# Causal masking and score matmuls of the attention, recast as 64×64 quadrants with a masked quadrant that is written once

A Trainium2 kernel in raw Bass, reviewed for correctness before it was run.

## The reference

~~~python
import numpy as np
import jax
import jax.numpy as jnp
def _softmax(x, axis=-1):
    return jax.nn.softmax(x, axis=axis)
def _gelu(x):
    return jax.nn.gelu(x, approximate=True)
def _silu(x):
    return jax.nn.silu(x)
def _sigmoid(x):
    return jax.nn.sigmoid(x)
def _layernorm(x, axis=-1, eps=1e-05):
    m = jnp.mean(x, axis=axis, keepdims=True)
    v = jnp.var(x, axis=axis, keepdims=True)
    return (x - m) / jnp.sqrt(v + eps)
def _scatter_add(tgt, idx, src, axis=0):
    return tgt.at[idx].add(src)
def _segment_sum(src, seg, n):
    return jax.ops.segment_sum(src, seg, n)
kernel_name = 'mk_decoder_preln_d1_seqx_r8_6743ec'
def setup_inputs(seed: int=0):
    np.random.seed(seed)
    _w = jnp.asarray
    def _rec_inputs():
        import jax
        import jax.numpy as jnp
        _rk = jax.random.key(seed)
        x = 0.0003765 + 1 * jax.random.normal(jax.random.fold_in(_rk, 1), (8, 128, 256), jnp.float32)
        _lenS = 128 - jax.random.randint(jax.random.fold_in(_rk, 7), (8,), 0, max(1, 128 // 4) + 1, jnp.int32)
        _lenS2 = 128 - jax.random.randint(jax.random.fold_in(_rk, 8), (8,), 0, max(1, 128 // 4) + 1, jnp.int32)
        _ctx_2048P = jax.random.normal(jax.random.fold_in(_rk, 11), (8, 16, 256), jnp.float32)
        _ctx_2048c = jax.random.dirichlet(jax.random.fold_in(_rk, 511), 0.3 * jnp.ones((16,), jnp.float32), (8, 128))
        _ctx_2048t = jnp.einsum('bsk,bkd->bsd', _ctx_2048c, _ctx_2048P)
        _ctx_2048t = _ctx_2048t * jax.lax.rsqrt(jnp.mean(jnp.square(_ctx_2048t)) + 1e-12) * 0.953939
        ctx_2048 = -0.000292821 + 1.00034 * (_ctx_2048t + 0.3 * jax.random.normal(jax.random.fold_in(_rk, 611), (8, 128, 256), jnp.float32))
        return (x, ctx_2048)
    x, ctx_2048 = _rec_inputs()
    def _L0_attn_setup():
        import jax, jax.numpy as jnp
        import numpy as np
        HEADS = 16
        key = jax.random.key(seed)
        ks = jax.random.split(key, 5)
        B, T, D = (2, 256, 256)
        s = 0.02
        return {'x': jax.random.normal(ks[0], (B, T, D), dtype=jnp.float32), 'Wq': jax.random.normal(ks[1], (D, D), dtype=jnp.float32) * s, 'Wk': jax.random.normal(ks[2], (D, D), dtype=jnp.float32) * s, 'Wv': jax.random.normal(ks[3], (D, D), dtype=jnp.float32) * s, 'Wo': jax.random.normal(ks[4], (D, D), dtype=jnp.float32) * s}
    _L0_attn_all = _L0_attn_setup()
    _L0_attn_in = {k: v for k, v in _L0_attn_all.items() if k in ('Wq', 'Wk', 'Wv', 'Wo')}
    del _L0_attn_all
    def _L0_xattn_setup():
        import jax, jax.numpy as jnp
        import numpy as np
        key = jax.random.key(seed)
        k1, k2, k3, k4, k5 = jax.random.split(key, 5)
        B, D_MODEL, L = (2, 128, 256)
        HEAD_DIM = 8
        H = D_MODEL // HEAD_DIM
        return {'k': jax.random.normal(k1, (B, D_MODEL, L), dtype=jnp.float32), 'v': jax.random.normal(k2, (B, D_MODEL, L), dtype=jnp.float32), 'q': jax.random.normal(k3, (B, D_MODEL, L), dtype=jnp.float32), 'ssm_kernel': jax.random.normal(k4, (H, L), dtype=jnp.float32), 'D': jax.random.normal(k5, (H,), dtype=jnp.float32), 'head_dim': HEAD_DIM}
    _L0_xattn_all = _L0_xattn_setup()
    _L0_xattn_in = {k: v for k, v in _L0_xattn_all.items() if k in ('ssm_kernel', 'D')}
    del _L0_xattn_all
    def _L0_ffn_setup():
        import jax, jax.numpy as jnp
        import numpy as np
        BLOCK_SIZE = 32
        HIDDEN_SIZE = 256
        MLP_DIM = 2048
        NVFP4_LUT = jnp.array([0.0, 0.5, 1.0, 1.5, 2.0, 3.0, 4.0, 6.0, 0.0, -0.5, -1.0, -1.5, -2.0, -3.0, -4.0, -6.0], dtype=jnp.float32)
        def dequant_nvfp4(W_packed, scales, block=BLOCK_SIZE):
            N = W_packed.shape[0]
            low = W_packed & 15
            high = W_packed >> 4 & 15
            idx = jnp.stack([low, high], axis=-1).reshape(N, -1)
            vals = NVFP4_LUT[idx]
            K = vals.shape[1]
            vals = vals.reshape(N, K // block, block) * scales[:, :, None]
            return vals.reshape(N, K)
        key = jax.random.key(seed)
        ks = jax.random.split(key, 7)
        x = jax.random.normal(ks[0], (4, 32, HIDDEN_SIZE), dtype=jnp.float32)
        gate_W_packed = jax.random.randint(ks[1], (MLP_DIM, HIDDEN_SIZE // 2), 0, 32, dtype=jnp.int32)
        gate_scales = jax.random.uniform(ks[2], (MLP_DIM, HIDDEN_SIZE // BLOCK_SIZE), dtype=jnp.float32) * 0.1 + 0.001
        up_W_packed = jax.random.randint(ks[3], (MLP_DIM, HIDDEN_SIZE // 2), 0, 32, dtype=jnp.int32)
        up_scales = jax.random.uniform(ks[4], (MLP_DIM, HIDDEN_SIZE // BLOCK_SIZE), dtype=jnp.float32) * 0.1 + 0.001
        down_W_packed = jax.random.randint(ks[5], (HIDDEN_SIZE, MLP_DIM // 2), 0, 32, dtype=jnp.int32)
        down_scales = jax.random.uniform(ks[6], (HIDDEN_SIZE, MLP_DIM // BLOCK_SIZE), dtype=jnp.float32) * 0.1 + 0.001
        return {'x': x, 'gate_W_packed': gate_W_packed, 'gate_scales': gate_scales, 'up_W_packed': up_W_packed, 'up_scales': up_scales, 'down_W_packed': down_W_packed, 'down_scales': down_scales}
    _L0_ffn_all = _L0_ffn_setup()
    _L0_ffn_in = {k: v for k, v in _L0_ffn_all.items() if k in ('gate_W_packed', 'gate_scales', 'up_W_packed', 'up_scales', 'down_W_packed', 'down_scales')}
    del _L0_ffn_all
    return {'x': x, 'ctx_2048': ctx_2048, 'L0_attn_Wq': _L0_attn_in['Wq'], 'L0_attn_Wk': _L0_attn_in['Wk'], 'L0_attn_Wv': _L0_attn_in['Wv'], 'L0_attn_Wo': _L0_attn_in['Wo'], 'L0_xattn_ssm_kernel': _L0_xattn_in['ssm_kernel'], 'L0_xattn_D': _L0_xattn_in['D'], 'L0_ffn_gate_W_packed': _L0_ffn_in['gate_W_packed'], 'L0_ffn_gate_scales': _L0_ffn_in['gate_scales'], 'L0_ffn_up_W_packed': _L0_ffn_in['up_W_packed'], 'L0_ffn_up_scales': _L0_ffn_in['up_scales'], 'L0_ffn_down_W_packed': _L0_ffn_in['down_W_packed'], 'L0_ffn_down_scales': _L0_ffn_in['down_scales']}
def reference(x, ctx_2048, L0_attn_Wq, L0_attn_Wk, L0_attn_Wv, L0_attn_Wo, L0_xattn_ssm_kernel, L0_xattn_D, L0_ffn_gate_W_packed, L0_ffn_gate_scales, L0_ffn_up_W_packed, L0_ffn_up_scales, L0_ffn_down_W_packed, L0_ffn_down_scales):
    import jax
    import jax.numpy as jnp
    def _L0_attn_ref(x, Wq, Wk, Wv, Wo):
        import jax, jax.numpy as jnp
        import numpy as np
        HEADS = 16
        B, T, _ = x.shape
        H = HEADS
        Dh = Wq.shape[1] // H
        q = (x @ Wq).reshape(B, T, H, Dh)
        k = (x @ Wk).reshape(B, T, H, Dh)
        v = (x @ Wv).reshape(B, T, H, Dh)
        scores = jnp.einsum('bthd,bshd->bhts', q, k)
        mask = jnp.tril(jnp.ones((T, T), dtype=scores.dtype))
        scores = scores * mask
        attn = jax.nn.softmax(scores / T ** 0.5, axis=-1)
        out = jnp.einsum('bhts,bshd->bthd', attn, v).reshape(B, T, H * Dh)
        return out @ Wo
    def _L0_xattn_ref(k, v, q, ssm_kernel, D, head_dim):
        import jax, jax.numpy as jnp
        import numpy as np
        B, HD, L = k.shape
        H = HD // head_dim
        fft_size = 2 * L
        k_ = k.reshape(B, H, head_dim, L)
        v_ = v.reshape(B, H, head_dim, L)
        q_ = q.reshape(B, H, head_dim, L)
        kv = jnp.einsum('bhil,bhjl->bijhl', k_, v_)
        kv_f = jnp.fft.rfft(kv, n=fft_size)
        kernel_f = jnp.fft.rfft(ssm_kernel, n=fft_size)
        y = jnp.fft.irfft(kv_f * kernel_f, n=fft_size)[..., :L]
        out = y + kv * D[None, None, None, :, None]
        out = jnp.einsum('bijhl,bhil->bjhl', out, q_)
        out = jnp.transpose(out, (0, 2, 1, 3)).reshape(B, H * head_dim, L)
        return out.astype(k.dtype)
    def _L0_ffn_ref(x, gate_W_packed, gate_scales, up_W_packed, up_scales, down_W_packed, down_scales):
        import jax, jax.numpy as jnp
        import numpy as np
        BLOCK_SIZE = 32
        HIDDEN_SIZE = 256
        MLP_DIM = 2048
        NVFP4_LUT = jnp.array([0.0, 0.5, 1.0, 1.5, 2.0, 3.0, 4.0, 6.0, 0.0, -0.5, -1.0, -1.5, -2.0, -3.0, -4.0, -6.0], dtype=jnp.float32)
        def dequant_nvfp4(W_packed, scales, block=BLOCK_SIZE):
            N = W_packed.shape[0]
            low = W_packed & 15
            high = W_packed >> 4 & 15
            idx = jnp.stack([low, high], axis=-1).reshape(N, -1)
            vals = NVFP4_LUT[idx]
            K = vals.shape[1]
            vals = vals.reshape(N, K // block, block) * scales[:, :, None]
            return vals.reshape(N, K)
        B, S, H = x.shape
        xt = x.reshape(B * S, H)
        Wg = dequant_nvfp4(gate_W_packed, gate_scales)
        Wu = dequant_nvfp4(up_W_packed, up_scales)
        Wd = dequant_nvfp4(down_W_packed, down_scales)
        gate = jnp.einsum('th,nh->tn', xt, Wg)
        up = jnp.einsum('th,nh->tn', xt, Wu)
        gelu = jnp.tanh(0.7978845608028654 * (gate + 0.044715 * gate ** 3)) * gate * 0.5 + gate * 0.5
        inter = gelu * up
        out = jnp.einsum('tn,hn->th', inter, Wd)
        return out.reshape(B, S, H)
    x = x + _L0_attn_ref(_layernorm(x, axis=-1), L0_attn_Wq, L0_attn_Wk, L0_attn_Wv, L0_attn_Wo)
    x = x + _L0_xattn_ref(ctx_2048, ctx_2048, _layernorm(x, axis=-1), L0_xattn_ssm_kernel, L0_xattn_D, 8)
    x = x + _L0_ffn_ref(_layernorm(x, axis=-1), L0_ffn_gate_W_packed, L0_ffn_gate_scales, L0_ffn_up_W_packed, L0_ffn_up_scales, L0_ffn_down_W_packed, L0_ffn_down_scales)
    return x
_drawn_inputs = setup_inputs
def setup_inputs(seed=0):
    import zlib
    import numpy as np
    out = dict(_drawn_inputs(seed))
    spreads = {}
    factors = {'L0_attn_Wq': 8.0, 'L0_attn_Wk': 8.0, 'L0_attn_Wv': 3.317, 'L0_attn_Wo': 3.328}
    for name, (base, spread) in spreads.items():
        noise = np.random.default_rng([zlib.crc32(name.encode()), seed]).standard_normal(out[name].shape)
        drawn = base * np.exp(spread * noise) if base else spread * noise
        out[name] = jnp.asarray(drawn.astype(out[name].dtype))
    for name, factor in factors.items():
        out[name] = (out[name] * factor).astype(out[name].dtype)
    return out
~~~

## The kernel before

This version passed the check below.

Parts that the change does not touch are left out, as marked.

~~~python
from contextlib import ExitStack
import concourse.bass as bass
from concourse import mybir
F32, F16, BF16, I32 = mybir.dt.float32, mybir.dt.float16, mybir.dt.bfloat16, mybir.dt.int32
F8, U8 = mybir.dt.float8e4, mybir.dt.uint8
ACT = mybir.ActivationFunctionType
ALU = mybir.AluOpType
AX = mybir.AxisListType
P = 128
B = 8
D = 256
CHUNKS = D // P
H = 16
DH = D // H
HD = 8
NPAIR = 5
NSLOT = 8
DIAG = 11
YROW = 52
MLP = 2048
STEPS = MLP // D
UNITS = STEPS * 4
RW = 4
HALF = 512
EPS = 1e-5
SCALE = 1.0 / 128 ** 0.5
NEG = -1.0e30
W_GAIN = 16.0
MAX_GAIN = 8.0
DECODE_GAIN = 2.0 ** 6 * W_GAIN
UP_SCALE = 1.0 / W_GAIN
def build(nc, x_d, ctx_d, wqkv_d, wo_d, ker_d, skip_d, gu_scale_d, down_scale_d, codes_d, out_d):
    scr = nc.dram_tensor("qk_scratch", (2, 2, 2, DH, H, HALF), F16, kind="Internal").ap()
    ctx = ExitStack()
    with ctx:
        def sb(name, shape, dt=F32):
            return ctx.enter_context(nc.sbuf_tensor(name, shape, dt))
        def sem(name):
            return ctx.enter_context(nc.semaphore(name))
        def view(ap, dims, offset=0):
            return bass.AP(ap.tensor, ap.offset + offset, [list(ap.ap[0])] + [list(d) for d in dims])
        X = sb("X", [P, B, D])
        XN = sb("XN", [P, B, D])
# ... lines 44 to 52 left out
        KVR = 4
        KV = arena[:, 3072:5632].rearrange("p (r m n) -> p r m n", r=KVR, m=2)
        T = arena[:, 5632:9728].rearrange("p (h l) -> p h l", h=H)
        Z = arena[:, 0:4096].rearrange("p (r n) -> p r n", r=2)
# ... lines 57 to 59 left out
        SOON = 2
        def codes(j):
            return (spare[:, 0:768] if j < SOON else arena[:, 5632 + 768 * (j % 2):6400 + 768 * (j % 2)]).bitcast(I32)
        def scales(j):
            return spare[:, 768:1536] if j < SOON else arena[:, 7168 + 768 * (j % 2):7936 + 768 * (j % 2)]
        def bits(j):
            return (xh32[:, 0:384] if j < SOON else arena[:, 8704:9088]).bitcast(I32)
        def bits2(j):
            return (xl32[:, 0:768] if j < SOON else arena[:, 4608:5376]).bitcast(I32)
        Wa = sb("Wa", [P, 4, 2, 768], F16)
        Wb = sb("Wb", [P, 4, 2, 768], F16)
        Wh = [Wa[:, 0], Wa[:, 1], Wb[:, 0], Wb[:, 1]]
        Wl = [Wa[:, 2], Wa[:, 3], Wb[:, 2], Wb[:, 3]]
        wqkv32 = Wb[:, :, :, :].rearrange("p a b c -> p (a b c)").bitcast(F32)[:, 0:1536].rearrange(
            "p (c w n) -> p c w n", c=CHUNKS, w=3)
        QK = sb("QK", [P, 2, 2, H // 2, HALF], F16)
        late = QK[:, 0].rearrange("p a b c -> p (a b c)").bitcast(F32)
        VR = 4
        val = late[:, 0:2048].rearrange("p (r t) -> p r t", r=VR)
        IR = 4
        ih = late[:, 2048:3072].bitcast(F16).rearrange("p (r t) -> p r t", r=IR)
        il = late[:, 3072:4096].bitcast(F16).rearrange("p (r t) -> p r t", r=IR)
        vaug = sb("vaug", [P, B, H, DH + 1])
        PR = 4
        PT = sb("PT", [P, PR, 4, P])
        pvs = sb("pvs", [P, 2, 512])
        nat_a = Wa[:, :, :, :].rearrange("p a b c -> p (a b c)")
        nat = [[(nat_a[:, 4096 * g + 2048 * k:4096 * g + 2048 * k + 2048] if 2 * g + k < 3 else
                 pvs[:, :, :].rearrange("p a b -> p (a b)").bitcast(F16)).rearrange(
                     "p (m s t) -> p m s t", m=2, s=2) for k in range(2)] for g in range(2)]
        tail = sb("tail", [P, H, DH + 1])
        num = sb("num", [P, H, DH + 1])
        minus = num[0:2, :, :].rearrange("p h d -> p (h d)").bitcast(F16)[:, 0:HALF]
        rec = sb("rec", [P, H])
        o_sb = sb("o_sb", [P, 2, D])
        oT = sb("oT", [P, 2, CHUNKS, P])
        qx = sb("qx", [P, 2, 2 * H, 16])
        R = sb("R", [P, 2, 2 * H, HD])
        stats = sb("stats", [P, B, 6])
        mv = sb("mv", [P, B, 2])
        veps = sb("veps", [P, B])
        shift = sb("shift", [P, B])
        rstd = sb("rstd", [P, B])
        nhalf = sb("nhalf", [P, B])
        eps = sb("eps", [P, 1])
        mx = sb("mx", [P, 2, H])
        ms = sb("ms", [P, 2, H])
        mp = sb("mp", [P, 2, 2 * H], F16)
        mT = sb("mT", [2 * H, 2, P], F16)
        em = sb("em", [P, 4, H])
        ident = sb("ident", [P, P])
        anti = sb("anti", [P, P])
        identb = sb("identb", [P, P], BF16)
        identh = sb("identh", [P, P], F16)
        later = sb("later", [P, P])
        swapb = sb("swapb", [P, P], BF16)
        nextb = sb("nextb", [P, P], BF16)
        prevb = sb("prevb", [P, P], BF16)
        above = sb("above", [P, 65], BF16)
        below = sb("below", [P, 65], BF16)
        guard = sb("guard", [P, 1])
        skip = sb("skip", [P, H])
        psum = ctx.enter_context(nc.psum_tensor("bank", [P, 8, 512], F32))
        bank = [psum[:, i, :] for i in range(8)]
        s_x = [sem(f"s_xin{pr}") for pr in range(4)]
        s_w = [sem(f"s_w{c}") for c in "qkvo"]
        s_skip = sem("s_skip")
        s_ctx = [sem(f"s_ctx{g}") for g in range(2)]
        s_toep = [sem(f"s_toep{g}") for g in range(2)]
        s_const = sem("s_const")
        s_zero = sem("s_zero")
        s_st = [sem(f"s_st{n}") for n in range(3)]
        s_mv = [sem(f"s_mv{n}") for n in range(3)]
        s_rstd = [sem(f"s_rstd{n}") for n in range(3)]
        s_veps = [sem(f"s_veps{n}") for n in range(3)]
        s_xn = [sem(f"s_xn{n}") for n in range(3)]
        s_xt = sem("s_xt")
        s_xth, s_xtl = sem("s_xth"), sem("s_xtl")
        s_wh, s_wl = sem("s_wh"), sem("s_wl")
        s_qk = sem("s_qk")
        s_qkh, s_qkl = sem("s_qkh"), sem("s_qkl")
        s_scr = [sem(f"s_scr{i}") for i in range(4)]
        s_pack = [[sem(f"s_pack{g}{k}") for k in range(2)] for g in range(2)]
        s_v, s_vs = sem("s_v"), sem("s_vs")
        s_tdiag = sem("s_tdiag")
        s_kv = [sem("s_kv0"), sem("s_kv1")]
        s_y, s_ys = [sem(f"s_y{c}") for c in range(2)], [sem(f"s_ys{c}") for c in range(2)]
        s_s, s_max = sem("s_s"), sem("s_max")
        s_mch = sem("s_mch")
        s_em = sem("s_em")
        s_mpt = sem("s_mpt")
        s_mt = sem("s_mt")
        s_ms, s_mhi = sem("s_ms"), sem("s_mhi")
        s_rows = [sem(f"s_rows{r}") for r in range(2)]
        s_minus = sem("s_minus")
        s_stt = sem("s_stt")
        s_exp, s_pv = sem("s_exp"), sem("s_pv")
        s_pvs, s_tok, s_suf = sem("s_pvs"), sem("s_tok"), sem("s_suf")
        s_och = sem("s_och")
        s_ot, s_ott, s_proj, s_x1 = sem("s_ot"), sem("s_ott"), sem("s_proj"), sem("s_x1")
        s_qt, s_qx, s_z, s_r = sem("s_qt"), sem("s_qx"), sem("s_z"), sem("s_r")
# ... lines 161 to 171 left out
        CONV_EARLY = 8
        EARLY = 4
        DECODE_AHEAD = 7
        WARM = (18, 4, 6)
        ORDER = ([(j, n, g) for g in range(2) for j in range(EARLY) for n in range(2)]
                 + [(j, n, g) for j in range(EARLY, STEPS) for n in range(2) for g in range(2)])
        last_of = {j: u for u, (j, _, _) in enumerate(ORDER)}
        def late_decode(u, at):
            j, rest = divmod(u - at + DECODE_AHEAD, 4)
            return [j] if rest == 0 and EARLY <= j < STEPS else []
        def lo_done(u):
            return (s_ilv, u + 1) if u < 2 * EARLY - 1 else (s_il, u - 2 * EARLY + 2)
        def conv_bank(h, lc):
            return bank[2 + (2 * h + lc) % 4] if h < CONV_EARLY else bank[6 + lc]
        def head_group(g):
            return g % 2, [4 * (g // 2) + j for j in range(4)]
        def load_codes(q, j):
            r = j % 2
            if j == 0:
                q.wait_ge(s_xt, 4)
            if j == SOON:
                for lc in range(2):
                    q.wait_ge(s_y[lc], H)
            before = j - 1 if j < SOON else j - 2
            if before >= 0:
                q.wait_ge(s_w32, 2 * (before + 1))
# ... lines 198 to 205 left out
        def _(sp):
# ... lines 207 to 227 left out
            for g in range(2):
                for par in range(2):
                    sp.dma_start(QK[64 * par + 48:64 * par + 50, g, 1],
                                 view(minus, [[0, H // 2], [1, HALF]])).then_inc(s_minus, 16)
            for g in range(2):
# ... lines 233 to 240 left out
                for k in range(2):
                    sp.wait_ge(s_scr[2 * g + k], 64)
                    for par in range(2):
                        for first, parts, row in ((0, 2, 0), (0, 1, 32)) if k == 0 else ((0, 1, 0), (0, 2, 16)):
                            src = scr[g, k, first:first + parts, :, par::2].rearrange("s d h t -> (s d) h t")
                            rows = 64 * par + row
                            sp.dma_start(QK[rows:rows + 16 * parts, g, k, :, :],
                                         src).then_inc(s_pack[g][k], 16)
            def max_rows(b):
                sp.wait_ge(s_mt, b + 1)
                for par in range(2):
                    rows = 64 * par + 48
                    sp.dma_start(QK[rows:rows + 2, b // 4, 0, :, P * (b % 4):P * (b % 4) + P],
                                 mT[H * par:H * par + H, b % 2, :]).then_inc(s_rows[b % 2], 16)
            def early_codes(j):
                load_codes(sp, j)
# ... lines 257 to 268 left out
                load_codes(sp, j)
            for b in range(0, B, 2):
                sp.wait_ge(s_fin, b + 2)
                sp.dma_start(out_d[b:b + 2].rearrange("b t d -> t b d"), XN[:, b:b + 2, :]).then_inc(s_out, 16)
            sp.wait_ge(s_out, 16 * B // 2)
        @block.gpsimd
        def _(pool):
            g_ = nc.gpsimd
            z = [0]
            def own(ins):
                z[0] += 1
                ins.then_inc(s_zero, 1)
                pool.wait_ge(s_zero, z[0])
            own(g_.memset(ident[:, :], 0.0))
            g_.affine_select(out=ident[:, :], in_=ident[:, :], compare_op=ALU.not_equal, fill=1.0, base=0,
                             pattern=[[-1, P]], channel_multiplier=1).then_inc(s_const, 1)
            own(g_.memset(anti[:, :], 0.0))
            g_.affine_select(out=anti[:, :], in_=anti[:, :], compare_op=ALU.not_equal, fill=1.0,
                             base=-(P - 1), pattern=[[1, P]], channel_multiplier=1).then_inc(s_const, 1)
            own(g_.memset(nhalf[:, :], -0.5))
            own(g_.memset(eps[:, :], EPS))
            g_.memset(minus, -MAX_GAIN).then_inc(s_const, 1)
            def rstds(ln, n0, n):
                if ln == 0:
                    own(g_.tensor_scalar(veps[:, n0:n0 + n], mv[:, n0:n0 + n, 1], EPS, None, ALU.add))
                    g_.tensor_tensor(rstd[:, n0:n0 + n], veps[:, n0:n0 + n], nhalf[:, n0:n0 + n],
                                     ALU.pow).then_inc(s_rstd[ln], n)
                else:
                    own(g_.tensor_tensor(rstd[:, n0:n0 + n], veps[:, n0:n0 + n], nhalf[:, n0:n0 + n], ALU.pow))
                    g_.tensor_scalar(shift[:, n0:n0 + 1], mv[:, n0:n0 + 1, 0], rstd[:, n0:n0 + 1], -1.0,
                                     ALU.mult, ALU.mult).then_inc(s_rstd[ln], 1)
            for n0, n in ((0, 2), (2, 2), (4, 4)):
                pool.wait_ge(s_mv[0], n0 + n)
                rstds(0, n0, n)
                if n0 == 2:
                    g_.memset(vaug[:, :, :, DH:DH + 1], 1.0).then_inc(s_const, 1)
            half = [slice(0, 64), slice(64, P)]
            for m, keep, base in ((above, ALU.is_ge, 0), (below, ALU.is_ge, -1)):
                sign = 1 if m is above else -1
                own(g_.memset(m[:, :], 0.0))
                for rows in half:
                    own(g_.affine_select(out=m[rows, :], in_=m[rows, :], compare_op=keep, fill=NEG, base=base,
                                         pattern=[[-sign, 65]], channel_multiplier=sign))
            own(g_.memset(swapb[:, :], 0.0))
            for base in (-64, 64):
                own(g_.affine_select(out=swapb[:, :], in_=swapb[:, :], compare_op=ALU.not_equal, fill=1.0,
                                     base=base, pattern=[[-1, P]], channel_multiplier=1))
            own(g_.memset(nextb[:, :], 0.0))
            own(g_.memset(prevb[:, :], 0.0))
            for rows in half:
                own(g_.affine_select(out=nextb[rows, 63:P], in_=nextb[rows, 63:P], compare_op=ALU.not_equal, fill=1.0,
                                     base=0, pattern=[[-1, 65]], channel_multiplier=1))
                own(g_.affine_select(out=nextb[rows, 0:63], in_=nextb[rows, 0:63], compare_op=ALU.not_equal, fill=1.0,
                                     base=0, pattern=[[0, 63]], channel_multiplier=1))
                own(g_.affine_select(out=prevb[rows, 0:64], in_=prevb[rows, 0:64], compare_op=ALU.not_equal, fill=1.0,
                                     base=1, pattern=[[-1, 64]], channel_multiplier=1))
                own(g_.affine_select(out=prevb[rows, 64:P], in_=prevb[rows, 64:P], compare_op=ALU.not_equal, fill=1.0,
                                     base=-63, pattern=[[0, 64]], channel_multiplier=1))
            own(g_.memset(identb[:, :], 0.0))
            g_.affine_select(out=identb[:, :], in_=identb[:, :], compare_op=ALU.not_equal, fill=1.0, base=0,
                             pattern=[[-1, P]], channel_multiplier=1).then_inc(s_const, 1)
            def products(h):
                m = 1
                if h >= KVR:
                    for lc in range(2):
                        pool.wait_ge(s_y[lc], h - KVR + 1)
                a = kx[:, m, :, h, :]
                g_.tensor_tensor(
                    view(KV[:, h % KVR, m, :], [[40, B], [8, NPAIR], [1, HD]]),
                    view(a, [[12 * H, B], [0, NPAIR], [1, HD]]),
                    view(a, [[12 * H, B], [1, NPAIR], [1, HD]]), ALU.mult).then_inc(s_kv[1], 1)
            pool.wait_ge(s_ctx[1], 16)
            for h in range(KVR):
                products(h)
            own(g_.memset(later[:, :], 1.0))
            g_.affine_select(out=later[:, :], in_=later[:, :], compare_op=ALU.is_gt, fill=0.0, base=0,
                             pattern=[[-1, P]], channel_multiplier=1).then_inc(s_const, 1)
            own(g_.memset(guard[:, :], 0.0))
            own(g_.affine_select(out=guard[:, :], in_=guard[:, :], compare_op=ALU.not_equal, fill=NEG,
                                 base=-(P - 1), pattern=[[0, 1]], channel_multiplier=1))
            own(g_.memset(identh[:, :], 0.0))
            g_.affine_select(out=identh[:, :], in_=identh[:, :], compare_op=ALU.not_equal, fill=1.0, base=0,
                             pattern=[[-1, P]], channel_multiplier=1).then_inc(s_const, 1)
            def max_pieces(b):
                r = b % 2
                pool.wait_ge(s_mhi, b + 1)
                hi = view(mp[:, r], [[16, 2], [4, 2], [1, 4]])
                lo = view(mp[:, r], [[16, 2], [4, 2], [1, 4]], 8)
                by_half = [[4, 2], [8, 2], [1, 4]]
                g_.tensor_tensor(lo, view(ms[:, r], by_half), hi, ALU.subtract).then_inc(s_mch, 1)
            def conv_products(b, lc):
                r = b % 2
                if lc == 0:
                    pool.wait_ge(s_qx, b + 1)
                    if b >= 2:
                        pool.wait_ge(s_r, 2 * (b - 1))
                if b == 0:
                    pool.wait_ge(s_ys[lc], 2 * H)
                rows, convolved, q = 1024 * lc, YROW * (B * lc + b), 16 * H * lc
                every = [2 * B * YROW, H]
                g_.tensor_tensor(view(Z[:, r], [[64, H], [1, NPAIR], [NSLOT, HD]], rows),
                                 view(Ys[:, 0, 0], [every, [DIAG, NPAIR], [1, HD]], convolved),
                                 view(qx[:, r], [[16, H], [1, NPAIR], [1, HD]], q), ALU.mult).then_inc(s_z, 1)
                g_.tensor_tensor(view(Z[:, r], [[64, H], [1, 3], [NSLOT, HD]], rows + NPAIR),
                                 view(Ys[:, 0, 0], [every, [DIAG - 1, 3], [1, HD]], convolved + DIAG - 1),
                                 view(qx[:, r], [[16, H], [-1, 3], [1, HD]], q + 7), ALU.mult).then_inc(s_z, 1)
            def decode_scale(j, nib):
                if nib == 0:
                    pool.wait_ge(s_bits, 5 * j + 5)
                    pool.wait_ge(s_code[j % 2], 48 * (j // 2 + 1))
                    if j == 0:
                        pool.wait_ge(s_v, B)
                    else:
                        pool.wait_ge(s_ffl, j)
                g_.tensor_tensor(W32[:, nib, :], bits(j)[:, 192 * nib:192 * nib + 192].bitcast(F8),
# ... lines 384 to 461 left out
        def _(sc):
# ... lines 463 to 512 left out
            def probs(b, p):
                n = 2 * b + p
                sc.wait_ge(s_stt, n + 1)
                if n >= 2:
                    sc.wait_ge(s_pv, 2 * (n - 1))
                s_.activation(PT[:, 2 * (n % 2):2 * (n % 2) + 2].rearrange("p g h t -> p g (h t)"), psum[:, 2:4, :],
                              ACT.Exp, scale=SCALE).then_inc(s_exp, 1)
            def pv_out(b):
                sc.wait_ge(s_pv, 4 * b + 4)
                if b >= 2:
                    sc.wait_ge(s_tok, b - 1)
                else:
                    sc.wait_ge(s_scr[3], 64)
                s_.activation(pvs[:, b % 2, :], bank[4 + b % 2][:, :], ACT.Copy).then_inc(s_pvs, 1)
# ... lines 527 to 541 left out
            def gate_gelu(u):
                if u == 0:
                    sc.wait_ge(s_s, 2 * B)
                    sc.wait_ge(s_stt, 2 * B)
                sc.wait_ge(s_g, u + 1)
                if u >= VR:
# ... lines 548 to 553 left out
            def ln_apply(ln, b):
                sc.wait_ge(s_x1 if ln == 1 else s_x2, b + 1)
                sc.wait_ge(s_rstd[ln], b + 1)
                if ln == 1 and b == 0:
# ... lines 558 to 751 left out
        def _(ve):
# ... lines 753 to 813 left out
            def pair_max(b, p):
                n = 2 * b + p
                if p == 0 and b >= 2:
                    ve.wait_ge(s_mch, b - 1)
                ve.wait_ge(s_s, n + 1)
                v_.tensor_reduce(mx[:, b % 2, 8 * p:8 * p + 8],
                                 psum[:, 0:2, :].rearrange("p g (h t) -> p (g h) t", h=4),
# ... lines 821 to 864 left out
            def w_lo(j):
                ve.wait_ge(s_ffh, j + 1)
                v_.scalar_tensor_tensor(out=Wl[j % RW].rearrange("p a b -> p (a b)"),
                                        in0=W32[:, :, :].rearrange("p a b -> p (a b)"), scalar=DECODE_GAIN,
                                        in1=Wh[j % RW].rearrange("p a b -> p (a b)"),
                                        op0=ALU.mult, op1=ALU.subtract).then_inc(s_ffl, 1)
            def sum_slots(b, half):
                ve.wait_ge(s_z, 4 * b + 2 * half + 2)
                if half == 0 and b >= 2:
                    ve.wait_ge(s_rt, b - 1)
                v_.tensor_reduce(R[:, b % 2, H * half:H * half + H],
                                 view(Z[:, b % 2], [[NSLOT, H * HD], [1, NSLOT]], 1024 * half),
                                 AX.X, ALU.add).then_inc(s_r, 1)
            def gate_up(u):
# ... lines 879 to 1048 left out
        def _(pe):
            t_ = nc.tensor
            mmul = t_.matmul
            pe.wait_ge(s_const, 1)
            def keep_busy(n):
                for _ in range(n):
                    mmul(bank[7][:, 0:P], ident[:, :], ident[:, :], start=True, stop=True)
            def transpose_x(g):
                for pr in range(2 * g, 2 * g + 2):
                    if g == 0:
                        keep_busy(WARM[pr])
                    for b in (2 * pr, 2 * pr + 1):
# ... lines 1061 to 1063 left out
                        for c in range(2):
                            last = t_.transpose(bank[pr % 2][:, 256 * (b % 2) + P * c:256 * (b % 2) + P * c + P],
                                                XN[:, b, P * c:P * c + P], ident[:, :])
                    last.then_inc(s_xt, 1)
            def three(out, ah, al, bh, bl, chunks):
                n = 0
                for c in chunks:
                    for a, w in ((ah, bh), (ah, bl), (al, bh)):
                        ins = mmul(out, a(c), w(c), start=(n == 0), stop=(n == 3 * len(chunks) - 1))
                        n += 1
                return ins
            def project_qk(g):
                pe.wait_ge(s_xtl, 2 * g + 2)
                for n in range(4):
                    if g:
                        pe.wait_ge(s_qkl, n + 1)
                    k, m = n // 2, n % 2
                    pe.wait_ge(s_wl, k + 1)
                    three(bank[2 + n][:, :],
                          lambda c: wqkvh[:, c, k, P * m:P * m + P], lambda c: wqkvl[:, c, k, P * m:P * m + P],
                          lambda c: xTh[:, c, HALF * g:HALF * g + HALF], lambda c: xTl[:, c, HALF * g:HALF * g + HALF],
                          range(2)).then_inc(s_qk, 1)
            def project_v(g):
                for b in range(4 * g, 4 * g + 4):
                    if b == 0:
                        pe.wait_ge(s_wl, 3)
                    if b >= 2:
                        pe.wait_ge(s_vs, b - 1)
                    three(bank[6 + b % 2][:, 0:D],
                          lambda c: xTh[:, c, P * b:P * b + P], lambda c: xTl[:, c, P * b:P * b + P],
                          lambda c: wqkvh[:, c, 2, :], lambda c: wqkvl[:, c, 2, :], range(2)).then_inc(s_v, 1)
            transpose_x(0)
            keep_busy(WARM[2])
            project_qk(0)
            transpose_x(1)
            project_v(0)
            project_qk(1)
            project_v(1)
            pe.wait_ge(s_qkl, 8)
            reader = {6: (s_vs, B), 7: (s_vs, B)}
            def take(n, last_reader, count):
                pe.wait_ge(*reader[n])
                reader[n] = (last_reader, count)
            def convolve(h, lc):
                if h >= CONV_EARLY:
                    take(6 + lc, s_ys[lc], 2 * h + 2)
                elif h >= 2:
                    pe.wait_ge(s_ys[lc], 2 * (h - 1))
                out = conv_bank(h, lc)[:, 0:320]
                if lc == 0:
                    pe.wait_ge(s_tdiag, h + 1)
                    pe.wait_ge(s_kv[0], h + 1)
                    mmul(out, T[:, h, 0:P], KV[:, h % KVR, 0, :], start=True, stop=True).then_inc(s_y[0], 1)
                else:
                    mmul(out, T[:, h, P:2 * P], KV[:, h % KVR, 0, :], start=True, stop=False)
                    pe.wait_ge(s_kv[1], h + 1)
                    mmul(out, T[:, h, 0:P], KV[:, h % KVR, 1, :], start=False, stop=True).then_inc(s_y[1], 1)
            def causal(banks, transposed):
                half = [slice(0, 64), slice(64, P)]
                for k in range(2):
                    for par in range(2):
                        rows = half[par]
                        if transposed:
                            pick = (identb if par else swapb) if k == 0 else prevb
                            m, cut, first = (below, 1, 64) if k == 0 else (below, 0, 0)
                        else:
                            pick = (swapb if par else identb) if k == 0 else nextb
                            m, cut, first = (above, 0, 0) if k == 0 else (above, 1, 64)
                        mmul(view(banks[par][:, :], [[P, 4], [1, 64]], first), pick[rows, :],
                             view(m[rows, cut:cut + 64], [[0, 4], [1, 64]]),
                             start=(k == 0), stop=False, skip_group_check=True)
            def scores(b, p):
                n = 2 * b + p
                if n == 0:
                    pe.wait_ge(s_xtl, 4)
                    pe.wait_ge(s_const, 5)
                else:
                    pe.wait_ge(s_max, n)
                causal(bank[0:2], False)
                for j in range(4):
                    for par in range(2):
                        pair = 4 * p + j
                        rows = slice(64 * par, 64 * par + 48)
                        last = mmul(bank[par][:, P * j:P * j + P], QK[rows, b // 4, 0, pair, P * (b % 4):P * (b % 4) + P],
                                    QK[rows, b // 4, 1, pair, P * (b % 4):P * (b % 4) + P], start=False, stop=(j == 3),
                                    skip_group_check=True)
                last.then_inc(s_s, 1)
            def scores_t(b, p):
                n = 2 * b + p
                if n == 0:
                    for lc in range(2):
                        pe.wait_ge(s_ys[lc], 2 * CONV_EARLY)
                    pe.wait_ge(s_minus, 64)
                else:
                    pe.wait_ge(s_exp, n)
                causal(bank[2:4], True)
                for j in range(4):
                    pair = 4 * p + j
                    for par in range(2):
                        rows = slice(64 * par, 64 * par + 50)
                        last = mmul(bank[2 + par][:, P * j:P * j + P], QK[rows, b // 4, 1, pair, P * (b % 4):P * (b % 4) + P],
                                    QK[rows, b // 4, 0, pair, P * (b % 4):P * (b % 4) + P], start=False, stop=(j == 3),
                                    skip_group_check=True)
                last.then_inc(s_stt, 1)
            def attend(b, g):
                n = 4 * b + g
                pe.wait_ge(s_exp, n // 2 + 1)
                if g == 0:
                    if b == 0:
                        pe.wait_ge(s_vs, B)
                        pe.wait_ge(s_const, 7)
                    if b >= 2:
                        pe.wait_ge(s_och, 4 * (b - 2) + 2)
                for j in range(4):
                    last = mmul(bank[4 + b % 2][32 * j:32 * j + DH + 1, P * g:P * g + P], vaug[:, b, 4 * g + j, :],
                                PT[:, n % PR, j, :], start=True, stop=True)
                last.then_inc(s_pv, 1)
            def gate_and_up(u):
                j, nib, g = ORDER[u]
                if u == 0:
                    pe.wait_ge(s_max, 2 * B)
                    pe.wait_ge(s_exp, 2 * B)
                if (j, nib) == (0, 0):
                    pe.wait_ge(s_ytl, 4 * g + 4)
                pe.wait_ge(s_ffl, j + 1)
                for w, (out, signal) in enumerate(((bank[2 * (u % 2)], s_g), (bank[2 * (u % 2) + 1], s_u))):
                    if u >= 2:
                        pe.wait_ge(s_gel if w == 0 else s_act, u - 1)
                    col = slice(256 * w + P * nib, 256 * w + P * nib + P)
                    three(out[:, :],
                          lambda c: Wh[j % RW][:, c, col], lambda c: Wl[j % RW][:, c, col],
                          lambda c: xTh[:, c, HALF * g:HALF * g + HALF],
                          lambda c: xTl[:, c, HALF * g:HALF * g + HALF], range(2)).then_inc(signal, 1)
            def down(u):
                j, nib, g = ORDER[u]
                if (j, nib) == (0, 0):
                    if g == 0:
                        pe.wait_ge(s_och, 4 * B)
                    else:
                        pe.wait_ge(s_x1, B)
                        pe.wait_ge(s_qx, B)
                        pe.wait_ge(s_ytl, B)
                if u < UNITS - 1:
                    pe.wait_ge(*lo_done(u))
                else:
                    pe.wait_ge(s_il_last, 1)
                for tt in range(4):
                    b = 4 * g + tt
                    out = bank[4 + b // 2][:, D * (b % 2):D * (b % 2) + D]
                    t = slice(P * tt, P * tt + P)
                    for n, (a, w) in enumerate(((ih, Wh), (ih, Wl), (il, Wh))):
                        last = mmul(out, a[:, u % IR, t], w[j % RW][:, nib, 512:768],
                                    start=((j, nib) == (0, 0) and tt % 2 == 0 and n == 0),
                                    stop=((j, nib) == (STEPS - 1, 1) and n == 2),
                                    skip_group_check=True)
                    if tt == 3 or tt == 1 and u == UNITS - 1:
                        last.then_inc(s_down, 1)
            def row_scores(b, p):
                if p == 0 and b % 4 == 0:
# ... lines 1223 to 1229 left out
            def add_cross(b):
                take(6, s_x2, b + 1)
                pe.wait_ge(s_r, 2 * b + 2)
                for c in range(2):
                    last = t_.transpose(bank[6][:, P * c:P * c + P],
                                        R[:, b % 2, H * c:H * c + H, :].rearrange("p h i -> p (h i)"), ident[:, :])
                last.then_inc(s_rt, 1)
            def turn_heads(b):
                take(7, s_ott, b + 1)
                pe.wait_ge(s_och, 4 * b + 4)
                for c in range(2):
                    last = t_.transpose(bank[7][:, P * c:P * c + P], o_sb[:, b % 2, P * c:P * c + P],
                                        ident[:, :])
                last.then_inc(s_ot, 1)
            def turn_max(b):
                take(7, s_mt, b + 1)
                pe.wait_ge(s_mch, b + 1)
                mmul(bank[7][0:2 * H, 0:P], mp[:, b % 2, :], identh[:, :], start=True, stop=True).then_inc(s_mpt, 1)
            def turn_query(b):
                take(6, s_qx, b + 1)
                pe.wait_ge(s_xn[1], b + 1)
                for c in range(2):
                    last = t_.transpose(bank[6][:, P * c:P * c + P], XN[:, b, P * c:P * c + P], ident[:, :])
                last.then_inc(s_qt, 1)
            def turn_values(b):
                pe.wait_ge(s_pvs, b + 1)
                for g in range(4):
                    last = t_.transpose(bank[4 + b % 2][:, P * g:P * g + P], pvs[:, b % 2, P * g:P * g + P],
                                        ident[:, :])
                last.then_inc(s_tok, 1)
                take(6, s_och, 4 * b + 1)
                mmul(bank[6][:, 0:272], later[:, :], vaug[:, b, :, :],
                     start=True, stop=True).then_inc(s_suf, 1)
            def project_out(b):
                take(7, s_x1, b + 1)
                pe.wait_ge(s_ott, b + 1)
                if b == 0:
                    pe.wait_ge(s_w[3], 16)
                mmul(bank[7][:, 0:D], ident[:, :], X[:, b, :], start=True, stop=False)
                for c in range(2):
                    last = mmul(bank[7][:, 0:D], oT[:, b % 2, c, :], wo[:, c, :], start=False, stop=(c == 1))
                last.then_inc(s_proj, 1)
            def turn_ffn(b):
                take(7, s_ytl, b + 1)
                pe.wait_ge(s_xn[2], b + 1)
                for c in range(2):
                    last = t_.transpose(bank[7][:, P * c:P * c + P], XN[:, b, c::2], ident[:, :])
                last.then_inc(s_yt, 1)
            convolve(0, 0)
            convolve(0, 1)
# ... lines 1280 to 1448 left out
def kernel(x, ctx_2048, L0_attn_Wq, L0_attn_Wk, L0_attn_Wv, L0_attn_Wo, L0_xattn_ssm_kernel, L0_xattn_D,
# ... lines 1450 to 1454 left out
    def arr(a):
        return np.asarray(a)
    def regroup(a, axis):
        a = arr(a)
        a = np.moveaxis(a, axis, 0)
        a = a.reshape(2, 4, 2, DH, D).transpose(0, 2, 1, 3, 4).reshape(D, D)
        return np.moveaxis(a, 0, axis)
    keys = arr(ctx_2048).transpose(2, 0, 1).reshape(2, P, B, H, HD)[:, ::-1]
    keys = np.concatenate([keys, keys[..., :4]], axis=-1)
    def dims_first(a):
        return arr(a).reshape(D, 2, H // 2, DH).transpose(0, 1, 3, 2).reshape(D, D)
    wqkv = np.stack([dims_first(L0_attn_Wq), dims_first(L0_attn_Wk), regroup(L0_attn_Wv, 1)])
    wo = regroup(L0_attn_Wo, 0)
    kernel_rows = np.zeros((H, 384), np.float32)
    kernel_rows[:, 128:] = arr(L0_xattn_ssm_kernel)
    def by_step(rows):
        k = rows.shape[1]
        return rows.reshape(STEPS, P, 2, k).transpose(0, 3, 2, 1).reshape(STEPS, k, 2 * P)
    down_codes = arr(L0_ffn_down_W_packed).T.reshape(STEPS, P, D)
    codes = np.concatenate([by_step(arr(L0_ffn_gate_W_packed)), by_step(arr(L0_ffn_up_W_packed)), down_codes],
                           axis=2)
    gu_scale = np.concatenate([by_step(arr(L0_ffn_gate_scales)), by_step(arr(L0_ffn_up_scales))], axis=2)
    down_scale = arr(L0_ffn_down_scales).T
    nc = bacc.Bacc("TRN2", target_bir_lowering=False, num_devices=1, dynamic_dma_scratch_size=1024)
    named = [("x", arr(x)), ("ctx", keys), ("wqkv", wqkv), ("wo", wo), ("ker", kernel_rows),
             ("skip", arr(L0_xattn_D)), ("gu_scale", gu_scale), ("down_scale", down_scale), ("codes", codes)]
    arrays, args = {}, []
    for name, a in named:
        a = np.ascontiguousarray(a)
        arrays[f"in_{name}"] = a
        args.append(nc.dram_tensor(f"in_{name}", a.shape, mybir.dt.from_np(a.dtype), kind="ExternalInput").ap())
    out = nc.dram_tensor("out", (B, P, D), F32, kind="ExternalOutput").ap()
    build(nc, *args, out)
    r = run_bass_kernel_spmd(nc, [arrays], core_ids=[0])
    return r.results[0]["out"]
~~~

## The change

The change stops computing score blocks that the causal mask hides entirely. `fill_masked` writes NEG once into the always-dark 64×64 quadrant of each head's slot in banks 0–1 and 2–3. `quadrants` then computes only the live parts of each score matrix on 64-column PE tiles and adds the triangular mask to the two diagonal blocks with an identity matmul. The swap and shift selector matrices are no longer needed, so their SBUF and the Pool work that built them go away.

~~~diff
--- before.py
+++ after.py
@@ -111,11 +111,8 @@
         anti = sb("anti", [P, P])
         identb = sb("identb", [P, P], BF16)
         identh = sb("identh", [P, P], F16)
         later = sb("later", [P, P])
-        swapb = sb("swapb", [P, P], BF16)
-        nextb = sb("nextb", [P, P], BF16)
-        prevb = sb("prevb", [P, P], BF16)
         above = sb("above", [P, 65], BF16)
         below = sb("below", [P, 65], BF16)
         guard = sb("guard", [P, 1])
         skip = sb("skip", [P, H])
@@ -308,23 +305,8 @@
                 own(g_.memset(m[:, :], 0.0))
                 for rows in half:
                     own(g_.affine_select(out=m[rows, :], in_=m[rows, :], compare_op=keep, fill=NEG, base=base,
                                          pattern=[[-sign, 65]], channel_multiplier=sign))
-            own(g_.memset(swapb[:, :], 0.0))
-            for base in (-64, 64):
-                own(g_.affine_select(out=swapb[:, :], in_=swapb[:, :], compare_op=ALU.not_equal, fill=1.0,
-                                     base=base, pattern=[[-1, P]], channel_multiplier=1))
-            own(g_.memset(nextb[:, :], 0.0))
-            own(g_.memset(prevb[:, :], 0.0))
-            for rows in half:
-                own(g_.affine_select(out=nextb[rows, 63:P], in_=nextb[rows, 63:P], compare_op=ALU.not_equal, fill=1.0,
-                                     base=0, pattern=[[-1, 65]], channel_multiplier=1))
-                own(g_.affine_select(out=nextb[rows, 0:63], in_=nextb[rows, 0:63], compare_op=ALU.not_equal, fill=1.0,
-                                     base=0, pattern=[[0, 63]], channel_multiplier=1))
-                own(g_.affine_select(out=prevb[rows, 0:64], in_=prevb[rows, 0:64], compare_op=ALU.not_equal, fill=1.0,
-                                     base=1, pattern=[[-1, 64]], channel_multiplier=1))
-                own(g_.affine_select(out=prevb[rows, 64:P], in_=prevb[rows, 64:P], compare_op=ALU.not_equal, fill=1.0,
-                                     base=-63, pattern=[[0, 64]], channel_multiplier=1))
             own(g_.memset(identb[:, :], 0.0))
             g_.affine_select(out=identb[:, :], in_=identb[:, :], compare_op=ALU.not_equal, fill=1.0, base=0,
                              pattern=[[-1, P]], channel_multiplier=1).then_inc(s_const, 1)
             def products(h):
@@ -1117,55 +1099,55 @@
                 else:
                     mmul(out, T[:, h, P:2 * P], KV[:, h % KVR, 0, :], start=True, stop=False)
                     pe.wait_ge(s_kv[1], h + 1)
                     mmul(out, T[:, h, 0:P], KV[:, h % KVR, 1, :], start=False, stop=True).then_inc(s_y[1], 1)
-            def causal(banks, transposed):
-                half = [slice(0, 64), slice(64, P)]
-                for k in range(2):
+            half = [slice(0, 64), slice(64, P)]
+            def fill_masked(banks, transposed):
+                dark, first = (half[1], 0) if transposed else (half[0], 64)
+                for par in range(2):
+                    rows = half[par]
+                    mmul(view(banks[par][dark, :], [[P, 4], [1, 64]], first), identb[rows, rows],
+                         view(above[rows, :], [[0, 4], [0, 64]], 64), start=True, stop=True, skip_group_check=True)
+            def quadrants(banks, transposed, rows_used, b, p):
+                mine, other = (1, 0) if transposed else (0, 1)
+                batch = P * (b % 4)
+                for j in range(4):
+                    pair = 4 * p + j
+                    for c in range(2):
+                        first, n = (64 * c, P - 64 * c) if transposed else (0, 64 + 64 * c)
+                        for par in range(2):
+                            rows = slice(64 * par, 64 * par + rows_used)
+                            mmul(banks[par][half[c], P * j + first:P * j + first + n],
+                                 QK[rows, b // 4, mine, pair, batch + 64 * c:batch + 64 * c + 64],
+                                 QK[rows, b // 4, other, pair, batch + first:batch + first + n], start=True, stop=False,
+                                 skip_group_check=True)
+                m, cut = (below, 1) if transposed else (above, 0)
+                for c in range(2):
                     for par in range(2):
                         rows = half[par]
-                        if transposed:
-                            pick = (identb if par else swapb) if k == 0 else prevb
-                            m, cut, first = (below, 1, 64) if k == 0 else (below, 0, 0)
-                        else:
-                            pick = (swapb if par else identb) if k == 0 else nextb
-                            m, cut, first = (above, 0, 0) if k == 0 else (above, 1, 64)
-                        mmul(view(banks[par][:, :], [[P, 4], [1, 64]], first), pick[rows, :],
-                             view(m[rows, cut:cut + 64], [[0, 4], [1, 64]]),
-                             start=(k == 0), stop=False, skip_group_check=True)
+                        last = mmul(view(banks[par][half[c], :], [[P, 4], [1, 64]], 64 * c), identb[rows, rows],
+                                    view(m[rows, :], [[0, 4], [1, 64]], cut), start=False, stop=True,
+                                    skip_group_check=True)
+                return last
             def scores(b, p):
                 n = 2 * b + p
                 if n == 0:
                     pe.wait_ge(s_xtl, 4)
                     pe.wait_ge(s_const, 5)
+                    fill_masked(bank[0:2], False)
                 else:
                     pe.wait_ge(s_max, n)
-                causal(bank[0:2], False)
-                for j in range(4):
-                    for par in range(2):
-                        pair = 4 * p + j
-                        rows = slice(64 * par, 64 * par + 48)
-                        last = mmul(bank[par][:, P * j:P * j + P], QK[rows, b // 4, 0, pair, P * (b % 4):P * (b % 4) + P],
-                                    QK[rows, b // 4, 1, pair, P * (b % 4):P * (b % 4) + P], start=False, stop=(j == 3),
-                                    skip_group_check=True)
-                last.then_inc(s_s, 1)
+                quadrants(bank[0:2], False, 48, b, p).then_inc(s_s, 1)
             def scores_t(b, p):
                 n = 2 * b + p
                 if n == 0:
                     for lc in range(2):
                         pe.wait_ge(s_ys[lc], 2 * CONV_EARLY)
                     pe.wait_ge(s_minus, 64)
+                    fill_masked(bank[2:4], True)
                 else:
                     pe.wait_ge(s_exp, n)
-                causal(bank[2:4], True)
-                for j in range(4):
-                    pair = 4 * p + j
-                    for par in range(2):
-                        rows = slice(64 * par, 64 * par + 50)
-                        last = mmul(bank[2 + par][:, P * j:P * j + P], QK[rows, b // 4, 1, pair, P * (b % 4):P * (b % 4) + P],
-                                    QK[rows, b // 4, 0, pair, P * (b % 4):P * (b % 4) + P], start=False, stop=(j == 3),
-                                    skip_group_check=True)
-                last.then_inc(s_stt, 1)
+                quadrants(bank[2:4], True, 50, b, p).then_inc(s_stt, 1)
             def attend(b, g):
                 n = 4 * b + g
                 pe.wait_ge(s_exp, n // 2 + 1)
                 if g == 0:
~~~

## The check

The check is the build for the chip, then a run in the instruction-level simulator with its race detector on. The run must end, and the outputs must be finite and agree with the reference within bounds. The ways it can end:

A. it passes
B. a data race: two accesses to the same memory (SBUF, PSUM or DRAM) that nothing orders, a PSUM bank conflict among them
C. a semaphore race: a wait that different increments can meet, or an increment or clear that is not ordered with a wait and can change what the wait sees
D. deadlock or hang: instructions wait on each other for ever, whether the build finds the cycle, the simulator stops, or the run times out
E. NaN or inf turns up in an output or on the way
F. wrong values: finite, but they differ from the reference by more than the check allows
G. a read of memory that was never written or still holds another tile's data, or an access out of bounds
H. the build refuses the kernel: no space, an operand or instruction that the hardware rules do not allow, or a check of the builder such as low-precision accumulation
I. the chip stops the program with an error

## The review, before the run

**Least trusted place: start flags in `quadrants`.** Each bank holds four heads (`P * j`). For a given bank and half `c`, four score matmuls run, j = 0..3, all with `start=True, stop=False`. The mask matmul over all four heads follows with `start=False`.

The Trainium skill's PSUM page says a starting matmul clears the written bits of the whole 2 KiB bank on every 32-partition quadrant it writes. It leaves the data alone. A matmul without start adds where the bit is set and overwrites where it is clear.

Trace bank 0, `scores`, c = 0, partitions 0–63:
- j=0 sets bits on columns 0–63.
- j=1 clears the bank's bits on those quadrants and sets 128–191.
- j=2 clears again and sets 256–319.
- j=3 clears again and sets only 384–447.
- The mask matmul writes columns 0–63, 128–191, 256–319 and 384–447. It adds only in the last range. In the other three the bits are clear, so the scores are replaced by 0 or NEG.

For c = 1, partitions 64–127, the diagonal columns 64–127 of j=0..2 are lost in the same way. The lower-left blocks survive because nothing rewrites them. `scores_t` does the same in banks 2–3 and also loses the subtracted maximum carried in rows 48–49.

The old kernel shows that the simulator clears bank-wide. `causal` used `start=(k == 0)` on half of the columns and no start on the other half. That second half still had set bits from the previous trip, so the version could pass only if the first start cleared them too. `down` is careful in the same way, with start only for `tt % 2 == 0`. `skip_group_check=True` means the group check will not object here. `start=(j == 0)` would have been correct.

**Size of the error.** Three of four heads in every group lose all scores on their two diagonal blocks. Allowed entries there become exp(0) = 1 instead of exp(SCALE·(score − max)). Query and key entries have a standard deviation near 2.5, so scaled scores spread by about 2. The first 64 queries lose every real score. The error then passes through Wo, the layernorms and the FFN, far beyond rounding.

**Finite?** The values are 0, NEG or real scores. The surviving lower-left scores are still covered by the row maximum from banks 0–1. Exponentials stay bounded and denominators positive, so no NaN is expected.

**Checked and found sound:**
- Dark quadrant: row scores use partitions 0–63, columns 64–127; transposed scores use partitions 64–127, columns 0–63. `above` column 64 is NEG on all 64 rows of each half.
- Later starts clear bits but not data, so the one-time fill persists. In the code shown, banks 0–1 get no other writer between the first `scores` and `gate_and_up`, nor banks 2–3 between the first `scores_t` and `gate_and_up`, which waits for `s_max` and `s_exp` at 2·B.
- Masks: `above` from column 0 keeps key ≤ query. `below` from column 1 keeps query ≥ key.
- `identb[rows, rows]` is a 64×64 identity for either half.
- Operand slices of QK: `mine`/`other`, `first` and `n` match the old stationary and moving sides.
- Row tiles: `par` fixes both the row half and the bank, so two row tiles never share a bank. Output starts are partitions 0 and 64, which are legal column positions.
- Semaphores: one `s_s` and one `s_stt` per call on the last matmul, as before. The waits on `s_max`, `s_exp`, `s_ys`, `s_minus` and `s_const` (5) are unchanged, and the fills come after the waits of the `n == 0` branches.
- `s_const` still reaches 5 at `identb`; no counted increment was removed. `own` counts itself, so dropping its calls is harmless.
- SBUF use shrinks. The zero-step moving pattern extends a form already in use.

Chances: A 4%, B 1%, C 0.5%, D 0.5%, E 1%, F 90%, G 1%, H 1.5%, I 0.5%.

Forecast: F

## The result

The version gave wrong values.

~~~text
output 0 (8, 128, 256): relative error 4.070e-01 (under 2e-2 is asked for); farthest at (0, 63, 255): 78.66376495361328 for -162.45913696289062
~~~

## The repair

A later version passed the same check. Against the failing version:

~~~diff
--- before.py
+++ after.py
@@ -1112,19 +1112,19 @@
                 batch = P * (b % 4)
                 for j in range(4):
                     pair = 4 * p + j
                     for c in range(2):
                         first, n = (64 * c, P - 64 * c) if transposed else (0, 64 + 64 * c)
                         for par in range(2):
                             rows = slice(64 * par, 64 * par + rows_used)
                             mmul(banks[par][half[c], P * j + first:P * j + first + n],
                                  QK[rows, b // 4, mine, pair, batch + 64 * c:batch + 64 * c + 64],
-                                 QK[rows, b // 4, other, pair, batch + first:batch + first + n], start=True, stop=False,
+                                 QK[rows, b // 4, other, pair, batch + first:batch + first + n], start=(j == 0), stop=False,
                                  skip_group_check=True)
                 m, cut = (below, 1) if transposed else (above, 0)
                 for c in range(2):
                     for par in range(2):
                         rows = half[par]
                         last = mmul(view(banks[par][half[c], :], [[P, 4], [1, 64]], 64 * c), identb[rows, rows],
                                     view(m[rows, :], [[0, 4], [1, 64]], cut), start=False, stop=True,
                                     skip_group_check=True)
                 return last
~~~

## Why

**The fault.** In `quadrants` every score matmul carries `start=True, stop=False`. The mask matmul that follows carries `start=False` and must add onto all four heads of the bank at once.

The four heads share one bank: `banks[par][half[c], P * j + first:P * j + first + n]` puts head slot j at column `P * j`. A start does not act on those columns alone. The Trainium skill's PSUM page states that it clears the written bits, not the data, over the whole 2 KiB bank on each 32-partition quadrant the matmul writes. A later matmul without start adds where the bit is set and overwrites where it is clear.

**Order of events, for one `par` and `c` = 0 in `scores`** (partitions 0–63, 64 columns per head):

- The j = 0 matmul sets the bits of columns 0–63.
- The j = 1 matmul clears them and sets 128–191.
- The j = 2 matmul clears those and sets 256–319.
- The j = 3 matmul clears those and sets 384–447.
- The mask matmul, `view(banks[par][half[c], :], [[P, 4], [1, 64]], 64 * c)`, writes all four ranges. It adds only in 384–447. In the other three it replaces the scores by 0 or `NEG`.

For `c` = 1 the same happens on partitions 64–127. There the diagonal columns of j = 0, 1 and 2 lose their scores. The lower-left blocks survive because no later matmul writes them. `scores_t` repeats the pattern in banks 2 and 3, and its diagonal blocks also lose the product of rows 48–49, which subtracts the row maximum.

Slots j = 0..2 in two banks and two values of `p` make 12 of the 16 heads. For queries 0–63 the diagonal block is the only live one, so in those heads they keep no real score. All values stay finite, so the check reports only a difference: `relative error 4.070e-01`. The farthest element, `(0, 63, 255)`, is a query of that first half, which fits.

**The repair.** One expression changes: `start=True` becomes `start=(j == 0)`. Now, in `quadrants`, only the j = 0 matmuls start, one for each `c` and `par`. The two values of `c` lie in different partition quadrants and the two of `par` in different banks, so neither clears the other's bits. Each j = 0 start clears the bits left by the previous call. The j = 1..3 matmuls then find clear bits in their own columns, overwrite the old scores there and set the bits. The mask matmul finds every bit in the columns it writes set and adds in all four heads.

This cures the arithmetic. It does not quiet a checker, since the check that failed compares numbers. The repaired version differs from the failing one in nothing else and passed.

**What has no part in it.** `fill_masked` stays as it was: its starts come before the first `quadrants` call of that pair of banks, and later starts clear bits without touching the NEG data. The removal of `swapb`, `nextb` and `prevb`, the masks `above` and `below`, and all semaphore waits are also unchanged by the repair.

**Not settled.** No run separates the harm done by `scores`, through the row maximum, from that done by `scores_t`, through the probabilities. How the lost scores pass through the handling of the maximum and of the masked-out tail is partly in lines left out, so 4.070e-01 itself is not derived here.

## On a chip

Yes, it would give wrong numbers on a chip as well, with no error raised. This rests on the PSUM page of the Trainium skill, which reports the bank-wide clearing as measured on trn2 and says that only a comparison against a reference catches it; no run on a chip is shown.

## The review in hindsight

The review was right in both letter and cause. The deciding step was to walk the four `start=True` matmuls of one bank in order and ask which bits were still set when the mask matmul arrived: "It adds only in the last range."

It also used the earlier version well. That version's `causal` started on half of the columns and relied on the other half being overwritten, which gives the right result only if a start clears the whole bank. Since that version passed, the simulator had to follow the bank-wide rule.

It named the fix that the repair made, `start=(j == 0)`, and saw that `skip_group_check=True` would keep the group check silent. Its statement that the first 64 queries lose every real score holds for the 12 affected heads, and the farthest element at row 63 agrees with it.

## What to carry to other kernels

When several accumulation groups in disjoint columns share a PSUM bank and a later matmul adds onto all of them, let only the first matmul issued in that bank and partition quadrant start; the other groups find clear bits and overwrite on their own. When a change reorders matmuls, for example from mask first to mask last, go through the start flags again and list which columns still have their bits set before each accumulating matmul. Where `skip_group_check=True` stands, the group check does not catch this fault, so the walk must be done by hand.
